# A change to a kernel

A Trainium2 kernel in raw Bass for eight cores. Each change is traced through the code before it is run; then its result is given, and at the end why.

## The inputs

From the reference program:

~~~python
kernel_name = 'mk_sandwich_d1_jaxref_1024_bd904d'
def setup_inputs(seed: int = 0):
    np.random.seed(seed)
    _w = jnp.asarray
    def _L0_attn_setup():
        import jax, jax.numpy as jnp
        import numpy as np
        B, N, E = (2, 2048, 1024)
        H, D = (16, 64)
        BASE = 10000.0
        EPS = 1e-05
        def _lrpe(x, offset=0):
            x = jax.nn.silu(x)
            b, n, h, d = x.shape
            inv_freq = BASE ** (-(jnp.arange(d // 2, dtype=jnp.float32) * 2.0) / d)
            pos = jnp.arange(n, dtype=jnp.float32) + offset
            ang = pos[:, None] * inv_freq[None, :]
            cos = jnp.cos(ang)[None, :, None, :].astype(x.dtype)
            sin = jnp.sin(ang)[None, :, None, :].astype(x.dtype)
            x1, x2 = (x[..., :d // 2], x[..., d // 2:])
            return jnp.concatenate([x1 * cos - x2 * sin, x1 * sin + x2 * cos], axis=-1)
        key = jax.random.key(seed)
        ks = jax.random.split(key, 8)
        std = 0.02
        return {'x': jax.random.normal(ks[0], (B, N, E), dtype=jnp.float32), 'Wq': jax.random.normal(ks[1], (E, E), dtype=jnp.float32) * std, 'Wk': jax.random.normal(ks[2], (E, E), dtype=jnp.float32) * std, 'Wv': jax.random.normal(ks[3], (E, E), dtype=jnp.float32) * std, 'Wo': jax.random.normal(ks[4], (E, E), dtype=jnp.float32) * std, 'Wg1': jax.random.normal(ks[5], (E, D), dtype=jnp.float32) * std, 'Wg2': jax.random.normal(ks[6], (D, E), dtype=jnp.float32) * std, 'gamma': jnp.ones((E,), dtype=jnp.float32), 'beta': jnp.zeros((E,), dtype=jnp.float32)}
    _L0_attn_in = _L0_attn_setup()
    def _L0_ffn_setup():
        import jax, jax.numpy as jnp
        import numpy as np
        B, F, D, H, E, K = (4, 2048, 1024, 2048, 8, 2)
        key = jax.random.key(seed)
        ks = jax.random.split(key, 9)
        sc = lambda k, shape, fan_in: jax.random.normal(k, shape, jnp.float32) * fan_in ** (-0.5)
        return {'x': jax.random.normal(ks[0], (B, F, D), jnp.float32), 'rw1': sc(ks[1], (D, D), D), 'rb1': jnp.zeros((D,), jnp.float32), 'rw2': sc(ks[2], (D, E), D), 'rb2': jnp.zeros((E,), jnp.float32), 'ew1': sc(ks[3], (E, D, H), D), 'eb1': jnp.zeros((E, H), jnp.float32), 'ew2': sc(ks[4], (E, H, D), H), 'eb2': jnp.zeros((E, D), jnp.float32)}
    _L0_ffn_in = _L0_ffn_setup()
    _d = {
        "L0_attn_x": _L0_attn_in["x"],
        "L0_attn_Wq": _L0_attn_in["Wq"],
        "L0_attn_Wk": _L0_attn_in["Wk"],
        "L0_attn_Wv": _L0_attn_in["Wv"],
        "L0_attn_Wo": _L0_attn_in["Wo"],
        "L0_attn_Wg1": _L0_attn_in["Wg1"],
        "L0_attn_Wg2": _L0_attn_in["Wg2"],
        "L0_attn_gamma": _L0_attn_in["gamma"],
        "L0_attn_beta": _L0_attn_in["beta"],
        "L0_ffn_rw1": _L0_ffn_in["rw1"],
        "L0_ffn_rb1": _L0_ffn_in["rb1"],
        "L0_ffn_rw2": _L0_ffn_in["rw2"],
        "L0_ffn_rb2": _L0_ffn_in["rb2"],
        "L0_ffn_ew1": _L0_ffn_in["ew1"],
        "L0_ffn_eb1": _L0_ffn_in["eb1"],
        "L0_ffn_ew2": _L0_ffn_in["ew2"],
        "L0_ffn_eb2": _L0_ffn_in["eb2"],
    }
    _x0 = _d["L0_attn_x"]
    _d["L0_attn_x"] = jax.random.normal(jax.random.fold_in(jax.random.key(seed), 1), (8, 4096, 1024), dtype=_x0.dtype)
    del _x0
    return _d
~~~

## The kernel

This version passes the check below. Parts that the changes do not touch are left out, as marked.

~~~python
import numpy as np
import ml_dtypes
from contextlib import ExitStack
import concourse.bass as bass
import concourse.mybir as mybir
from concourse.bass_utils import run_bass_kernel_spmd
F32 = mybir.dt.float32
BF16 = mybir.dt.bfloat16
U32 = mybir.dt.uint32
AF = mybir.ActivationFunctionType
ALU = mybir.AluOpType
AX = mybir.AxisListType
NB, NTOK, E = 8, 4096, 1024
H, D = 16, 64
C = 128
NCH = NTOK // C
KT = E // 128
NEXP, DH = 8, 2048
KT2 = DH // 128
EPS = 1e-5
RBASE = 10000.0
UNIT = 128
TB = 2 * UNIT
NPAIR, NSINGLE = 32, 7
NBLK = NPAIR + NSINGLE
NEVEN = 20
FIRST1 = 25
NCOL = 2 * NEVEN
NPAD = TB
NROW = NEXP * NTOK + NBLK * TB
NIT = NCH + 3
GROUPS = [(4 * g, 4) for g in range(7)] + [(28, 3), (31, 1)]
NG = len(GROUPS)
NX = 7
NT = 3
NL = 8
NY = 12
SKIP = 4096
# ... lines 39 to 51 left out
class Steps:
    def __init__(self, eng, sem):
        self.eng, self.sem, self.n = eng, sem, 0
    def done(self, inst):
        inst.then_inc(self.sem, 1)
        self.n += 1
    def wait(self):
        self.eng.wait_ge(self.sem, self.n)
def transpose_order():
    uses = [("ln", 0)]
    for i in range(NIT):
        for kind, c in (("t", i - 3), ("o", i - 2), ("ln", i + 1), ("q", i), ("k", i)):
            if 0 <= c < NCH and (kind, c) != ("ln", 0):
                uses.append((kind, c))
    return {use: n + 1 for n, use in enumerate(uses)}
def group_of(c):
    return next(g for g, (first, n) in enumerate(GROUPS) if first <= c < first + n)
def r1_tiles(i):
    if i < 6:
        return None, ()
    if i >= NCH:
        return 6 + i - NCH, range(4 if i == NCH else 0, KT)
    m = (i - 6) % 4 * 2
    return (i - 6) // 4, (m, m + 1)
def logits_group(i):
    if i > NCH:
        return 6 + i - NCH - 1
    return (i - 10) // 4 if i >= 10 and (i - 10) % 4 == 0 else None
def ranks_group(i):
    return (i - 11) // 4 if i >= 11 and (i - 11) % 4 == 0 and i < NCH else None
def ranks_late(i):
    return 6 + i - NCH - 1 if i > NCH else None
def count(n, buffers):
    return len(range(n, NCH, buffers))
def halves(b):
    return (1,) if b >= FIRST1 and b % 2 == 1 else (0, 1)
def upto(b):
    return sum(len(halves(n)) for n in range(b))
def nth(b, j):
    return upto(b) + halves(b).index(j) + 1
def pairs_upto(b):
    return sum(len(halves(n)) == 2 for n in range(b))
def user_of(b, j):
    return b - 1 if j in halves(b - 1) else b - 2
def sums_of(b, j):
    return j if len(halves(b)) == 2 else 0
def same_parity(b):
    return sum(len(halves(n)) for n in range(b % 2, b + 1, 2))
TR = transpose_order()
def build():
    nc = bass.Bass("TRN2", target_bir_lowering=False)
    dt = nc.dram_tensor
    x = dt("x", [NTOK, E], F32, kind="ExternalInput")
    Wq = dt("Wq", [E, E], F32, kind="ExternalInput")
    Wk = dt("Wk", [E, E], F32, kind="ExternalInput")
    Wv = dt("Wv", [E, E], F32, kind="ExternalInput")
    Wo = dt("Wo", [E, E], F32, kind="ExternalInput")
    Wg1 = dt("Wg1", [E, D], F32, kind="ExternalInput")
    Wg2 = dt("Wg2", [D, E], F32, kind="ExternalInput")
    gamma_fm = dt("gamma_fm", [128, KT], F32, kind="ExternalInput")
    beta_fm = dt("beta_fm", [128, KT], F32, kind="ExternalInput")
    rw1 = dt("rw1", [E, E], F32, kind="ExternalInput")
    rb1_fm = dt("rb1_fm", [128, KT], F32, kind="ExternalInput")
    rw2 = dt("rw2", [E, NEXP], F32, kind="ExternalInput")
    rb2_b = dt("rb2_b", [128, NEXP], F32, kind="ExternalInput")
    ew1 = dt("ew1", [NEXP * 128, KT * DH], F32, kind="ExternalInput")
    eb1_rows = dt("eb1_rows", [NEXP * 128, KT2], F32, kind="ExternalInput")
    ew2 = dt("ew2", [NEXP * 128, KT2 * E], F32, kind="ExternalInput")
    eb2 = dt("eb2", [NEXP, E], F32, kind="ExternalInput")
    cosr = dt("cosr", [C, NCH * 32], F32, kind="ExternalInput")
    sinr = dt("sinr", [C, NCH * 32], F32, kind="ExternalInput")
    triu_in = dt("triu", [C, C], F32, kind="ExternalInput")
    ltri_in = dt("ltri", [C, C], F32, kind="ExternalInput")
    ident_in = dt("ident", [C, C], F32, kind="ExternalInput")
    out = dt("out", [NTOK, E], F32, kind="ExternalOutput")
    x1s = dt("x1s", [NTOK, E], F32, kind="Internal")
    ts_ = dt("ts", [NTOK + NPAD, E], BF16, kind="Internal")
    ys = dt("ys", [NTOK + NPAD, E], F32, kind="Internal")
    slots = dt("slots", [NROW, 3], F32, kind="Internal")
    w1s = dt("w1s", [NEXP * 128, KT * DH], BF16, kind="Internal")
    w2s = dt("w2s", [NEXP * 128, KT2 * E], BF16, kind="Internal")
    with ExitStack() as ctx:
        def sb(name, shape, d):
            return ctx.enter_context(nc.sbuf_tensor(name, shape, d))
        def ps(name, shape, d):
            return ctx.enter_context(nc.psum_tensor(name, shape, d))
        def sem(name):
            return ctx.enter_context(nc.semaphore(name))
        half = KT * DH
        wA = sb("wA", [128, 2 * half], BF16)
        wB = sb("wB", [128, 2 * half], BF16)
        w1b = [wA[:, 0:half], wB[:, 0:half]]
        w2b = [wA[:, half:2 * half], wB[:, half:2 * half]]
        def square(w, n):
            return w[:, n * KT * E:(n + 1) * KT * E].rearrange("p (k n) -> p k n", k=KT)
# ... lines 147 to 154 left out
        def carver():
            taken = [0]
            def take(n, d=BF16):
                o, m = taken[0], n * (2 if d == F32 else 1)
                taken[0] = o + m
                v = scr[:, o:o + m]
                return v.bitcast(F32) if d == F32 else v
            return take
# ... lines 163 to 184 left out
        used = [0]
        def temp(n, d=F32):
            o = used[0]
            m = n if d == F32 else n // 2
            used[0] = o + m
            return room[:, o:o + m] if d == F32 else room[:, o:o + m].bitcast(d)
        cmp = temp(NEXP * 32, BF16).rearrange("p (x i) -> p x i", x=NEXP)
        nn = temp(2 * NEXP).rearrange("p (a x) -> p a x", a=2)
        Sn = temp(NEXP)
        cum = temp(2 * NEXP).rearrange("p (a x) -> p a x", a=2)
        wgt = temp(2 * NEXP).rearrange("p (a x) -> p a x", a=2)
        m1, qq = temp(1), temp(1)
        G = temp(2 * NCOL * 8, BF16).rearrange("p (a c x) -> p a c x", a=2, x=8)
        Gn = temp(2 * NCOL * 8, BF16).rearrange("p (a c x) -> p a c x", a=2, x=8)
        es = temp(2 * NCOL).rearrange("p (a c) -> p a c", a=2)
        ss = temp(2 * NCOL).rearrange("p (a c) -> p a c", a=2)
        isS, bey, ee, vv, tt, same, wf = [temp(NCOL) for _ in range(7)]
        fS = temp(8)
        take = carver()
        xg = [take(2 * E).rearrange("p (a n) -> p a n", a=2) for _ in range(2)]
        xT = [take(KT * TB).rearrange("p (k t) -> p k t", k=KT) for _ in range(2)]
        hT = take(KT2 * TB).rearrange("p (k t) -> p k t", k=KT2)
        yo = take(2 * E, F32).rearrange("p (a n) -> p a n", a=2)
        eb2b = [take(E, F32) for _ in range(2)]
        x1x = take(5 * E, F32).rearrange("p (a n) -> p a n", a=5)
        take = carver()
# ... lines 211 to 213 left out
        def x1_of(c):
            if c < 24:
                return x1h[c // 8][:, c % 8, :], c // 8
            return (x1x[:, c - 24, :], 3) if c < 29 else (x1l[:, c - 29, :], 4)
# ... lines 218 to 253 left out
        kk = sb("kk", [128, 2, NCOL], F32)
        rR = sb("rR", [128, NCOL], F32)
        oS = sb("oS", [128, 8], F32)
        pcol = sb("pcol", [128, 1], F32)
        ones8 = sb("ones8", [128, NEXP], F32)
        lidx = sb("lidx", [128, NCOL], U32)
        lidx1 = sb("lidx1", [128, 8], U32)
        eidx = sb("eidx", [128, NCOL], U32)
        bidx = sb("bidx", [128, NCOL], U32)
        widx = sb("widx", [128, NCOL], U32)
        lst = [sb(f"lst{i}", [128, 2, 3], F32) for i in range(NL)]
        eb1b = [sb(f"eb1b{i}", [128, KT2], F32) for i in range(4)]
        init = og[:, 0:768].rearrange("p (i c) -> p i c", c=3)
        zero = sb("zero", [128, E // 2], F32)
        zpad = rt
        pa = ps("pa", [128, 1024], F32)
        pb = ps("pb", [128, 1024], F32)
        pc = ps("pc", [128, 1024], F32)
        pT = ps("pT", [128, KT, C], BF16)
        pS = ps("pS", [128, 512], F32)
# ... lines 274 to 285 left out
        t_out = [sem(f"t_out{n}") for n in range(NT)]
        y_zero = sem("y_zero")
        cast0_out = [sem("cast0_out0"), sem("cast0_out1")]
        cast_out = sem("cast_out")
        list_out, pad_out = sem("list_out"), sem("pad_out")
# ... lines 291 to 317 left out
        w1_in = [sem("w1_in0"), sem("w1_in1")]
        w2_in = [sem("w2_in0"), sem("w2_in1")]
        w1_pre, w2_pre = sem("w1_pre"), sem("w2_pre")
# ... lines 321 to 329 left out
        def prog_sync(e):
# ... lines 331 to 349 left out
            e.dma_start(ts_[NTOK:NTOK + NPAD, :].rearrange("(p a) n -> p (a n)", a=2), zb
                        ).then_inc(pad_out, 16)
            for a in range(2):
                e.dma_start(ys[NTOK + a * 128:NTOK + (a + 1) * 128, :], zpad).then_inc(pad_out, 16)
            e.wait_ge(v_init, 3)
            e.wait_ge(wv_in, 16)
            for c in range(4, NX):
                e.dma_start(xb[c], x[c * C:(c + 1) * C, :]).then_inc(x_in[c], 16)
            for i in range(NIT):
                c = i - 3
                if c >= 0:
                    e.wait_ge(t_done, c + 1)
                    e.dma_start(ts_[c * C:(c + 1) * C, :], tb[c % NT]).then_inc(t_out[c % NT], 16)
                c = i - 2
                if 0 <= c < NCH:
# ... lines 365 to 375 left out
                if i == NCH:
                    e.wait_ge(cast0_out[0], 16)
                    e.wait_ge(k_mm, NCH)
                    e.dma_start(w1b[0], w1s[0:128, :]).then_inc(w1_pre, 16)
                if i == NIT - 1:
                    e.wait_ge(cast0_out[1], 16)
                    e.wait_ge(v_mm, NCH)
                    e.wait_ge(ao_mm, NCH)
                    e.dma_start(w2b[0], w2s[0:128, :]).then_inc(w2_pre, 16)
            for n in range(NX):
                e.wait_ge(x1_out[n], 16 * count(n, NX))
            x1v = x1s[:, :].rearrange("(c p) n -> p c n", p=C)
            e.wait_ge(h_mm, KT2 * (NBLK - 1))
            e.dma_start(x1x, x1v[:, 24:29, :]).then_inc(x1_in[3], 16)
            e.dma_start(x1h[0], x1v[:, 0:8, :]).then_inc(x1_in[0], 16)
            e.wait_ge(o_mm, upto(NBLK - 1))
            e.dma_start(x1h[1], x1v[:, 8:16, :]).then_inc(x1_in[1], 16)
            e.wait_ge(h_mm, KT2 * NBLK)
            e.dma_start(x1h[2], x1v[:, 16:24, :]).then_inc(x1_in[2], 16)
            e.wait_ge(y_add[0], 16 * NBLK)
# ... lines 396 to 403 left out
        def prog_gpsimd(e):
            def load(dst, src, signal):
                e.dma_start(dst, src[:, :].rearrange("(k p) n -> p k n", p=128)
                            ).then_inc(signal, 16)
            e.dma_start(identbf[:, :], ident_in[:, :]).then_inc(id_in, 16)
            load(Wq_bf, Wq, wq_in)
# ... lines 410 to 418 left out
            def rstd(kind, n, eps, nmr):
                e.wait_ge(mv_done[kind], n)
                step.done(e.tensor_scalar(ve[:, kind, 1:2], mv[:, kind, 1:2], eps, None, ALU.add))
                step.done(e.tensor_scalar(ve[:, kind, 0:1], mv[:, kind, 0:1], -1.0, None, ALU.mult))
                step.wait()
                step.done(e.tensor_tensor(rs[:, kind, 0:1], ve[:, kind, 1:2], mhalf[:, :], ALU.pow))
                step.wait()
                e.tensor_tensor(nmr, ve[:, kind, 0:1], rs[:, kind, 0:1], ALU.mult
                                ).then_inc(rs_done[kind], 1)
            step.done(e.memset(mhalf[:, :], -0.5))
            step.wait()
            rstd(X, 1, EPS, rs[:, X, 1:2])
            iu = init.bitcast(U32)
# ... lines 432 to 458 left out
            def scatter(c):
                g = group_of(c)
                if c == 0:
                    e.wait_ge(list_out, 32)
                    e.wait_ge(g_init, 17)
                if c == GROUPS[g][0]:
                    e.wait_ge(ridx_done, g + 1)
                    e.wait_ge(pay_done, g + 1)
                for k in range(2):
                    e.indirect_dma_start(
                        slots[:, :], bass.IndirectOffsetOnAxis(ridx[:, c, k:k + 1], 0),
                        pay[:, c, k, :], None).then_inc(slot_out, 16)
            for i in range(NIT):
                if i + 1 < NCH:
                    e.wait_ge(ln1_done, i + 1)
                    rstd(X, i + 2, EPS, rs[:, X, 1:2])
                if i % 2 == 0 and i < 4 * NEXP:
                    n = i // 4
                    rows = slice(n * 128, (n + 1) * 128)
                    signal = cast_out if n else cast0_out[i // 2 % 2]
                    if i % 4 == 0:
                        e.dma_start(w1s[rows, :], ew1[rows, :], max_dma_last_dim=8192
                                    ).then_inc(signal, 16)
                    else:
                        e.dma_start(w2s[rows, :], ew2[rows, :], max_dma_last_dim=8192
                                    ).then_inc(signal, 16)
                if 12 <= i < NCH:
                    scatter(i - 12)
                elif i in (NCH, NCH + 1):
                    for n in range(2):
                        scatter(20 + 2 * (i - NCH) + n)
                elif i == NIT - 1:
                    for c in range(24, 28):
                        scatter(c)
                c = i
# ... lines 494 to 520 left out
            for q in range(NCH // 2):
# ... lines 522 to 526 left out
                step.done(e.tensor_scalar(ve[:, k, 0], mv[:, k, 0], -1.0, None, ALU.mult))
                step.wait()
                step.done(e.tensor_tensor(rs[:, k, 0], ve[:, k, 1],
                                          mhalf[:, :].to_broadcast([128, 2]), ALU.pow))
                step.wait()
                step.done(e.tensor_tensor(ve[:, k, 0], ve[:, k, 0], rs[:, k, 0], ALU.mult))
                step.wait()
                e.tensor_tensor(rs[:, k, 1], ve[:, k, 0], nm3[:, 2 * q:2 * q + 2], ALU.add
                                ).then_inc(frs_done, 1)
        def blocks_gpsimd(e):
            last_row, last_token = e.to_reg(NEXP * 128 - 1), e.to_reg(NTOK + NPAD - 1)
            last_expert = e.to_reg(NEXP - 1)
            def list_in(b):
                if len(halves(b)) == 2:
                    e.indirect_dma_start(
                        lst[b % NL][:, :, :].rearrange("p a c -> p (a c)"), None,
                        slots[:, :].rearrange("(r a) c -> r (a c)", a=2),
                        bass.IndirectOffsetOnAxis(lidx[:, b:b + 1], 0)).then_inc(lst_in[b % NL], 16)
                else:
                    n = (b - FIRST1) // 2
                    e.indirect_dma_start(
                        lst[b % NL][:, 1, :], None, slots[:, :],
                        bass.IndirectOffsetOnAxis(lidx1[:, n:n + 1], 0)).then_inc(lst_in[b % NL], 16)
            def tokens_in(b):
                e.wait_ge(lst_in[b % NL], 16 * (b // NL + 1))
                ids = lst[b % NL][:, :, :].bitcast(U32)
                for j in halves(b):
                    e.indirect_dma_start(
                        xg[b % 2][:, j, :], None, ts_[:, :],
                        bass.IndirectOffsetOnAxis(ids[:, j, 0:1], 0)).then_inc(xg_in[b % 2], 16)
            def bias1_in(b):
                e.indirect_dma_start(
                    eb1b[b % 4][:, :], None, eb1_rows[:, :],
                    bass.IndirectOffsetOnAxis(eidx[:, b:b + 1], 0)).then_inc(eb1_in[b % 4], 16)
            def bias2_in(b):
                e.indirect_dma_start(
                    eb2b[b % 2], None, eb2[:, :],
                    bass.IndirectOffsetOnAxis(bidx[:, b:b + 1], 0),
                    bounds_check=last_expert, oob_is_err=False).then_inc(eb2_in[b % 2], 16)
            def weights_in(b, dst, table, signal):
                e.indirect_dma_start(
                    dst[b % 2], None, table[:, :],
                    bass.IndirectOffsetOnAxis(widx[:, b:b + 1], 0),
                    bounds_check=last_row, oob_is_err=False).then_inc(signal[b % 2], 16)
            e.wait_ge(table_done, 1)
            e.wait_ge(slot_out, 16 * 2 * NCH)
            for b in range(4):
                list_in(b)
            for b in range(2):
                bias1_in(b)
            e.wait_ge(pad_out, 48)
            for n in range(NT):
                e.wait_ge(t_out[n], 16 * count(n, NT))
            tokens_in(0)
            e.wait_ge(cast_out, 16 * 2 * (NEXP - 1))
            e.wait_ge(r1_mm, NG * KT)
            weights_in(1, w1b, w1s, w1_in)
            e.wait_ge(w1_pre, 16)
            weights_in(0, w1b, w1s, w1_in)
            tokens_in(1)
            e.wait_ge(w2_pre, 16)
            weights_in(0, w2b, w2s, w2_in)
            for n in range(NX):
                e.wait_ge(x1_out[n], 16 * count(n, NX))
            e.wait_ge(l_mm, NG)
            weights_in(1, w2b, w2s, w2_in)
            for b in range(2):
                bias2_in(b)
            e.wait_ge(y_zero, 16 * NCH)
            for b in range(NBLK):
                if b + 4 < NBLK:
                    list_in(b + 4)
                if b + 2 < NBLK:
                    if b >= 2:
                        e.wait_ge(h_ev, KT2 * (b - 1))
                    bias1_in(b + 2)
                    e.wait_ge(xt_mm, upto(b + 1))
                    e.wait_ge(base_done, upto(b + 1))
                    tokens_in(b + 2)
                    e.wait_ge(h_mm, KT2 * (b + 1))
                    weights_in(b + 2, w1b, w1s, w1_in)
                if b > 0:
                    e.wait_ge(y_add[0], 16 * b)
                    e.wait_ge(y_add[1], 16 * pairs_upto(b))
                ids = lst[b % NL][:, :, :].bitcast(U32)
                for j in halves(b):
                    n = sums_of(b, j)
                    e.wait_ge(o_ev, nth(b, j))
                    e.indirect_dma_start(
                        ys[:, :], bass.IndirectOffsetOnAxis(ids[:, j, 0:1], 0), yo[:, n, :], None,
                        bounds_check=last_token, compute_op=ALU.add).then_inc(y_add[n], 16)
                if b + 2 < NBLK:
                    weights_in(b + 2, w2b, w2s, w2_in)
                    bias2_in(b + 2)
        def prog_tensor(e):
            def transposes(src, kind, c):
                n = TR[(kind, c)]
                e.wait_ge(tr_ev, n - 1)
                for j in range(KT):
                    t = e.transpose(pT[:, j, :], src[:, j * 128:(j + 1) * 128], identbf[:, :])
                t.then_inc(tr_mm, 1)
            def project(dst, lhs, w, signal):
                for nh in range(2):
                    for k in range(KT):
                        m = e.matmul(dst[:, nh * 512:(nh + 1) * 512], lhs[:, k, :],
                                     w[:, k, nh * 512:(nh + 1) * 512],
                                     start=(k == 0), stop=(k == KT - 1))
                m.then_inc(signal, 1)
            def energies(c, a):
                for j in range(4):
                    tile = 4 * a + j
                    for par in range(2):
                        rows = slice(64 * par, 64 * par + 64)
                        col = par * 512 + j * 128
                        m = e.matmul(pa[:, col:col + 128], kT[rows, tile, :], qT[rows, tile, :],
                                     start=True, stop=True)
                m.then_inc(en_mm, 1)
# ... lines 644 to 804 left out
        def logits(e, g):
            e.wait_ge(l_ev, g)
            for s in range(GROUPS[g][1]):
                for k in range(KT):
                    mm = e.matmul(pl[:, s * NEXP:(s + 1) * NEXP], r1b[:, k, s * C:(s + 1) * C],
                                  rw2_bf[:, k, :], start=(k == 0), stop=(k == KT - 1))
            mm.then_inc(l_mm, 1)
        def ranks(e, g):
# ... lines 813 to 826 left out
            e.matmul(at, ones128[:, :], carry[:, :].unsqueeze(1).to_broadcast([128, n, NEXP]),
                     start=False, stop=True, skip_group_check=True).then_inc(rank_mm, 1)
        def blocks_tensor(e):
            e.wait_ge(x1_done, NCH)
            e.wait_ge(tr_ev, len(TR))
            e.wait_ge(sbf_done, 2 * NCH)
            for b in range(NBLK):
                if b == 0:
                    tokens_t(e, 0)
                    e.wait_ge(table_done, 1)
                if b == 0:
                    e.wait_ge(w1_pre, 16)
                e.wait_ge(w1_in[b % 2], 16 * (b // 2 + 1))
                e.wait_ge(xt_ev, upto(b + 1))
                if b > 0:
                    e.wait_ge(o_ev, nth(user_of(b, 0), 0))
                cols = slice(halves(b)[0] * C, TB)
                for m in range(KT2):
                    n = b * KT2 + m
                    if n >= 4:
                        e.wait_ge(h_ev, n - 3)
                    for k in range(KT):
                        mm = e.matmul(ph[m % 4][:, cols],
                                      w1b[b % 2][:, k * DH + m * 128:k * DH + (m + 1) * 128],
                                      xT[b % 2][:, k, cols], start=(k == 0), stop=(k == KT - 1))
                    mm.then_inc(h_mm, 1)
                if b + 1 < NBLK:
                    tokens_t(e, b + 1)
                if b == 0:
                    e.wait_ge(w2_pre, 16)
                e.wait_ge(w2_in[b % 2], 16 * (b // 2 + 1))
                e.wait_ge(h_ev, KT2 * (b + 1) - 2)
                for j in halves(b):
                    if b > 0 and j == 1:
                        e.wait_ge(o_ev, upto(b))
                    for nh in range(2):
                        for k in range(KT2):
                            if j == halves(b)[0] and nh == 0 and k == KT2 - 2:
                                e.wait_ge(h_ev, KT2 * (b + 1))
                            mm = e.matmul(po[j][:, nh * 512:(nh + 1) * 512],
                                          hT[:, k, j * C:(j + 1) * C],
# ... lines 868 to 870 left out
        def tokens_t(e, b):
            e.wait_ge(xg_in[b % 2], 16 * same_parity(b))
            for j in halves(b):
                if b > 0:
                    e.wait_ge(xt_ev, nth(user_of(b, j), j))
                for k in range(KT):
                    t = e.transpose(pt[j][:, k, :], xg[b % 2][:, j, k * 128:(k + 1) * 128],
                                    identbf[:, :])
                t.then_inc(xt_mm, 1)
        def prog_scalar(e):
            def norm(dst, src, kind, n, signal):
                e.wait_ge(rs_done[kind], n)
                e.activation(dst, src, AF.Identity, bias=rs[:, kind, 1:2], scale=rs[:, kind, 0:1]
                             ).then_inc(signal, 1)
            def evict_t(dst, kind, c):
                e.wait_ge(tr_mm, TR[(kind, c)])
                e.copy(dst, pT[:, :, :]).then_inc(tr_ev, 1)
            e.wait_ge(x_in[0], 16)
            norm(lnb, xb[0], X, 1, ln1_done)
            evict_t(ln1T, "ln", 0)
            tiles = 0
            for i in range(NIT):
                c = i - 3
                if c >= 0:
                    if c >= NT:
                        e.wait_ge(t_out[c % NT], 16 * (c // NT))
                        e.wait_ge(tr_mm, TR[("t", c - NT)])
                    norm(tb[c % NT], xb[c % NX], X1, c + 1, t_done)
                c = i - 2
# ... lines 900 to 988 left out
            for b in range(NBLK):
# ... lines 990 to 993 left out
                for m in range(KT2):
                    e.wait_ge(h_mm, b * KT2 + m + 1)
                    e.activation(hT[:, m, cols], ph[m % 4][:, cols], AF.Silu,
                                 bias=eb1b[b % 4][:, m:m + 1]).then_inc(h_ev, 1)
# ... lines 998 to 1009 left out
        def routed_s(e, g):
            e.wait_ge(dd_done, g + 1)
            e.wait_ge(pay_done, g)
            n = GROUPS[g][1]
            e.activation(dth[:, 0:n], dd[:, 0:n], AF.Tanh, scale=0.5).then_inc(dth_done, 1)
        def rope(e, step, src, rot, dst, c, signal):
            sv = src.rearrange("p (h a d) -> p h a d", h=H, a=2)
            rv = rot.rearrange("p (h a d) -> p h a d", h=H, a=2)
# ... lines 1018 to 1022 left out
            s32 = src.rearrange("p (g d) -> p g d", d=32)
            step.wait()
            step.done(e.tensor_tensor(
                s32, s32, cosb[:, c, :].unsqueeze(1).to_broadcast([128, 2 * H, 32]), ALU.mult))
            step.wait()
            for a, op in ((0, ALU.subtract), (1, ALU.add)):
                e.tensor_tensor(dv[:, :, a, :], sv[:, :, a, :], rv[:, :, a, :], op
                                ).then_inc(signal, 1)
        def prog_vector(e):
            step = Steps(e, v_step)
            def then(inst):
                step.done(inst)
                step.wait()
            def stats(src, kind, signal):
                for nh in range(2):
                    step.done(e.bn_stats(st[:, kind, nh, :], src[:, nh * 512:(nh + 1) * 512]))
                step.wait()
                e.bn_aggr(mv[:, kind, :], st[:, kind, :, :].rearrange("p a b -> p (a b)")
                          ).then_inc(signal, 1)
            def masks(c, a):
                e.wait_ge(en_mm, 2 * c + a + 1)
                for par in range(2):
                    e.tensor_tensor(eT[:, a, par, :, :],
                                    pa[:, par * 512:(par + 1) * 512].rearrange(
                                        "p (j t) -> p j t", j=4),
                                    trium[:, :].unsqueeze(1).to_broadcast([128, 4, C]), ALU.mult
                                    ).then_inc(mask_done, 1)
            def logits_ev(g):
                n = GROUPS[g][1]
                e.wait_ge(l_mm, g + 1)
                e.tensor_tensor(lsb[:, 0:n, :], pl[:, 0:n * NEXP].rearrange("p (s x) -> p s x", s=n),
                                rb2_sb[:, :].unsqueeze(1).to_broadcast([128, n, NEXP]), ALU.add
                                ).then_inc(l_ev, 1)
            def choices(g):
# ... lines 1057 to 1060 left out
                for s in range(n):
                    step.done(e.max(mx[:, s, :], lsb[:, s, :]))
                step.wait()
                for s in range(n):
                    step.done(e.max_index(ix[:, s, :], mx[:, s, :], lsb[:, s, :]))
                e.wait_ge(dth_done, g)
                e.tensor_tensor(dd[:, 0:n], mx[:, 0:n, 0], mx[:, 0:n, 1], ALU.subtract
                                ).then_inc(dd_done, 1)
                step.wait()
                then(e.tensor_copy(ixf[:, 0:n, :], ix[:, 0:n, 0:2]))
                for k in range(2):
# ... lines 1072 to 1074 left out
                if g > 0:
                    e.wait_ge(rank_mm, g)
                    step.done(e.tensor_tensor(carry[:, :], carry[:, :], Ms[:, :], ALU.add))
                step.wait()
                e.tensor_tensor(Mb[:, 0:n, :], oh[:, 0, 0:n, :], oh[:, 1, 0:n, :], ALU.add
                                ).then_inc(m_done, 1)
# ... lines 1081 to 1083 left out
            def ranks_ev(g):
                n = GROUPS[g][1]
                e.wait_ge(rank_mm, g + 1)
                e.tensor_tensor(tmp[:, 0:n, :], prk[:, 0:n * NEXP].rearrange("p (s x) -> p s x", s=n),
                                base8[:, 0:n, :], ALU.add).then_inc(rank_ev, 1)
            def places(g):
# ... lines 1090 to 1097 left out
                for k in range(2):
                    step.done(e.tensor_tensor(prod[:, k, 0:n, :], oh[:, k, 0:n, :], tmp[:, 0:n, :],
                                              ALU.mult))
                step.wait()
                for k in range(2):
                    step.done(e.reduce_sum(rf[:, 0:n, k], prod[:, k, 0:n, :], axis=AX.X))
                step.wait()
                e.tensor_copy(ridx[:, cs, :], rf[:, 0:n, :]).then_inc(ridx_done, 1)
            def block_table():
# ... lines 1107 to 1127 left out
                for a in range(2):
                    step.done(e.tensor_tensor(
                        G[:, a, :, 0:7], kk[:, a, :].unsqueeze(2).to_broadcast([128, NCOL, 7]),
                        cum[:, a, 0:7].unsqueeze(1).to_broadcast([128, NCOL, 7]), ALU.is_ge))
                step.wait()
                for a in range(2):
                    step.done(e.reduce_sum(es[:, a, :], G[:, a, :, 0:7], axis=AX.X))
                    step.done(e.tensor_tensor(
                        Gn[:, a, :, 0:7], G[:, a, :, 0:7],
                        wgt[:, a, 0:7].unsqueeze(1).to_broadcast([128, NCOL, 7]), ALU.mult))
                step.wait()
                for a in range(2):
                    step.done(e.reduce_sum(ss[:, a, :], Gn[:, a, :, 0:7], axis=AX.X))
                then(e.tensor_tensor(ee, es[:, 1, :], es[:, 0, :], ALU.subtract))
                step.done(e.tensor_tensor(ee, ee, isS, ALU.mult))
                step.done(e.tensor_tensor(vv, kk[:, 0, :], ss[:, 0, :], ALU.subtract))
                then(e.scalar_tensor_tensor(tt, ss[:, 1, :], nn[:, 1, 0:1], kk[:, 0, :], ALU.add,
                                            ALU.subtract))
                step.done(e.tensor_tensor(ee, ee, es[:, 0, :], ALU.add))
                then(e.tensor_tensor(tt, tt, ss[:, 0, :], ALU.add))
                one = lambda t: t.rearrange("p (i a) -> p a i", a=2)[:, 1, FIRST1 // 2:NEVEN]
                step.done(e.tensor_tensor(tt, tt, isS, ALU.mult))
                step.done(e.tensor_tensor(fS, one(bey), oS[:, :], ALU.subtract))
                step.done(e.tensor_scalar(wf, ee, 128.0, pcol[:, :], ALU.mult, ALU.add))
                step.done(e.tensor_scalar(same[:, 0:1], ee[:, 0:1], 0.0, None, ALU.is_equal))
                step.done(e.memset(same[:, 1:2], 0.0))
                then(e.tensor_tensor(same[:, 2:NCOL], ee[:, 2:NCOL], ee[:, 0:NCOL - 2],
                                     ALU.is_equal))
                step.done(e.tensor_tensor(vv, vv, tt, ALU.add))
                step.done(e.tensor_tensor(fS, fS, one(isS), ALU.mult))
                step.done(e.tensor_copy(eidx[:, :], wf))
                step.done(e.scalar_tensor_tensor(widx[:, :], same, float(SKIP), wf,
                                                 ALU.mult, ALU.add))
                step.done(e.tensor_copy(bidx[:, 0:2], ee[:, 0:2]))
                then(e.scalar_tensor_tensor(bidx[:, 2:NCOL], same[:, 2:NCOL], float(SKIP),
                                            ee[:, 2:NCOL], ALU.mult, ALU.add))
                step.done(e.tensor_tensor(fS, fS, oS[:, :], ALU.add))
                then(e.scalar_tensor_tensor(tt, ee, float(NTOK // TB), vv, ALU.mult, ALU.add))
                step.done(e.tensor_scalar(lidx[:, :], tt, float(TB // 2), pcol[:, :],
                                          ALU.mult, ALU.add))
                then(e.scalar_tensor_tensor(fS, one(tt), 2.0, fS, ALU.mult, ALU.add))
                step.done(e.tensor_scalar(lidx1[:, :], fS, float(UNIT), pcol[:, :],
                                          ALU.mult, ALU.add))
                step.wait()
                e.engine_nop().then_inc(table_done, 1)
            def tokens_ev(b):
                if b >= 2:
                    e.wait_ge(h_mm, KT2 * (b - 1))
                for j in halves(b):
                    e.wait_ge(xt_mm, nth(b, j))
                    e.tensor_copy(xT[b % 2][:, :, j * C:(j + 1) * C], pt[j]).then_inc(xt_ev, 1)
            def blocks():
                for b in range(NBLK):
# ... lines 1181 to 1184 left out
                    for j in halves(b):
# ... lines 1186 to 1188 left out
                        if b > 0:
                            e.wait_ge(y_add[sums_of(b, j)], 16 * (pairs_upto(b) if j and
                                                                  sums_of(b, j) else b))
                        then(e.tensor_scalar(sums, eb2b[b % 2], lst[b % NL][:, j, 1:2], None,
# ... lines 1193 to 1209 left out
            for i in range(NIT):
# ... lines 1211 to 1216 left out
                if c < NCH:
                    if c == 0:
                        e.wait_ge(tab_in, 32)
                        e.wait_ge(pad_out, 48)
                    e.wait_ge(q_silu, c + 1)
                    if c > 0:
# ... lines 1223 to 1280 left out
            e.wait_ge(rank_mm, NG)
            step.wait()
            e.tensor_tensor(carry[:, :], carry[:, :], Ms[:, :], ALU.add).then_inc(m_done, 1)
            block_table()
# ... lines 1285 to 1305 left out
_NC_CACHE = None
def _get_nc():
    global _NC_CACHE
    if _NC_CACHE is None:
        _NC_CACHE = build()
    return _NC_CACHE
def kernel(**inputs):
# ... lines 1313 to 1315 left out
    by_partition = lambda a: f32(a.reshape(NEXP, -1, 128, a.shape[2]).transpose(0, 2, 1, 3)
                                 .reshape(NEXP * 128, -1))
    base = {
        "Wq": g["L0_attn_Wq"], "Wk": g["L0_attn_Wk"], "Wv": g["L0_attn_Wv"],
        "Wo": g["L0_attn_Wo"], "Wg1": g["L0_attn_Wg1"], "Wg2": g["L0_attn_Wg2"],
        "gamma_fm": f32(g["L0_attn_gamma"].reshape(KT, 128).T),
        "beta_fm": f32(g["L0_attn_beta"].reshape(KT, 128).T),
        "rw1": g["L0_ffn_rw1"],
        "rb1_fm": f32(g["L0_ffn_rb1"].reshape(KT, 128).T),
        "rw2": g["L0_ffn_rw2"],
        "rb2_b": f32(np.broadcast_to(g["L0_ffn_rb2"], (128, NEXP))),
        "ew1": by_partition(g["L0_ffn_ew1"]),
        "eb1_rows": f32(g["L0_ffn_eb1"].reshape(NEXP, KT2, 128).transpose(0, 2, 1)
                        .reshape(NEXP * 128, KT2)),
        "ew2": by_partition(g["L0_ffn_ew2"]),
        "eb2": g["L0_ffn_eb2"],
        "cosr": cos_rep, "sinr": sin_rep, "triu": triu, "ident": ident,
        "ltri": np.triu(np.ones((C, C), dtype=np.float32), 1),
    }
    xfull = g["L0_attn_x"]
    in_maps = []
    for b in range(NB):
        m = dict(base)
        m["x"] = np.ascontiguousarray(xfull[b])
# ... lines 1340 to 1346 left out
~~~

## The check

Each version is built for the chip and then run in the instruction-level simulator with its race detector on. The run must end, and the outputs must be finite and agree with the reference within bounds. A version can fail by a data race, a semaphore race, a deadlock, NaN or inf, wrong values, a read of memory that it has not written, or a refusal by the build. The simulator fills memory that was never written with NaN and refuses most reads of bytes that still belong to an earlier tile.

## Change 1, to the kernel above

~~~diff
--- before.py
+++ after.py
@@ -26,6 +26,8 @@
 NEVEN = 20
 FIRST1 = 25
 NCOL = 2 * NEVEN
+NCAST = 6
+NF32 = NCOL
 NPAD = TB
 NROW = NEXP * NTOK + NBLK * TB
 NIT = NCH + 3
@@ -95,6 +97,8 @@
     return b - 1 if j in halves(b - 1) else b - 2
 def sums_of(b, j):
     return j if len(halves(b)) == 2 else 0
+def fetches(b):
+    return sum(3 if n < NF32 else 1 for n in range(b % 2, b + 1, 2))
 def same_parity(b):
     return sum(len(halves(n)) for n in range(b % 2, b + 1, 2))
 TR = transpose_order()
@@ -114,9 +118,9 @@
     rb1_fm = dt("rb1_fm", [128, KT], F32, kind="ExternalInput")
     rw2 = dt("rw2", [E, NEXP], F32, kind="ExternalInput")
     rb2_b = dt("rb2_b", [128, NEXP], F32, kind="ExternalInput")
-    ew1 = dt("ew1", [NEXP * 128, KT * DH], F32, kind="ExternalInput")
+    ew1 = dt("ew1", [NEXP * 128 * 2, KT * DH // 2], F32, kind="ExternalInput")
     eb1_rows = dt("eb1_rows", [NEXP * 128, KT2], F32, kind="ExternalInput")
-    ew2 = dt("ew2", [NEXP * 128, KT2 * E], F32, kind="ExternalInput")
+    ew2 = dt("ew2", [NEXP * 128 * 2, KT2 * E // 2], F32, kind="ExternalInput")
     eb2 = dt("eb2", [NEXP, E], F32, kind="ExternalInput")
     cosr = dt("cosr", [C, NCH * 32], F32, kind="ExternalInput")
     sinr = dt("sinr", [C, NCH * 32], F32, kind="ExternalInput")
@@ -128,8 +132,8 @@
     ts_ = dt("ts", [NTOK + NPAD, E], BF16, kind="Internal")
     ys = dt("ys", [NTOK + NPAD, E], F32, kind="Internal")
     slots = dt("slots", [NROW, 3], F32, kind="Internal")
-    w1s = dt("w1s", [NEXP * 128, KT * DH], BF16, kind="Internal")
-    w2s = dt("w2s", [NEXP * 128, KT2 * E], BF16, kind="Internal")
+    w1s = dt("w1s", [NCAST * 128, KT * DH], BF16, kind="Internal")
+    w2s = dt("w2s", [NCAST * 128, KT2 * E], BF16, kind="Internal")
     with ExitStack() as ctx:
         def sb(name, shape, d):
             return ctx.enter_context(nc.sbuf_tensor(name, shape, d))
@@ -198,7 +202,7 @@
         Gn = temp(2 * NCOL * 8, BF16).rearrange("p (a c x) -> p a c x", a=2, x=8)
         es = temp(2 * NCOL).rearrange("p (a c) -> p a c", a=2)
         ss = temp(2 * NCOL).rearrange("p (a c) -> p a c", a=2)
-        isS, bey, ee, vv, tt, same, wf = [temp(NCOL) for _ in range(7)]
+        isS, bey, ee, vv, tt, same, wf, raw, skip, wk = [temp(NCOL) for _ in range(10)]
         fS = temp(8)
         take = carver()
         xg = [take(2 * E).rearrange("p (a n) -> p a n", a=2) for _ in range(2)]
@@ -261,6 +265,7 @@
         eidx = sb("eidx", [128, NCOL], U32)
         bidx = sb("bidx", [128, NCOL], U32)
         widx = sb("widx", [128, NCOL], U32)
+        widx32 = sb("widx32", [128, 2, NF32], U32)
         lst = [sb(f"lst{i}", [128, 2, 3], F32) for i in range(NL)]
         eb1b = [sb(f"eb1b{i}", [128, KT2], F32) for i in range(4)]
         init = og[:, 0:768].rearrange("p (i c) -> p i c", c=3)
@@ -472,16 +477,13 @@
                 if i + 1 < NCH:
                     e.wait_ge(ln1_done, i + 1)
                     rstd(X, i + 2, EPS, rs[:, X, 1:2])
-                if i % 2 == 0 and i < 4 * NEXP:
-                    n = i // 4
-                    rows = slice(n * 128, (n + 1) * 128)
-                    signal = cast_out if n else cast0_out[i // 2 % 2]
-                    if i % 4 == 0:
-                        e.dma_start(w1s[rows, :], ew1[rows, :], max_dma_last_dim=8192
-                                    ).then_inc(signal, 16)
-                    else:
-                        e.dma_start(w2s[rows, :], ew2[rows, :], max_dma_last_dim=8192
-                                    ).then_inc(signal, 16)
+                for n in range(2 * NCAST):
+                    if n * NCH // (2 * NCAST) == i:
+                        rows = slice(n // 2 * 128, (n // 2 + 1) * 128)
+                        dst, src = ((w1s, ew1), (w2s, ew2))[n % 2]
+                        e.dma_start(dst[rows, :], src[:, :].rearrange("(r q) n -> r (q n)", q=2)[rows, :],
+                                    max_dma_last_dim=8192
+                                    ).then_inc(cast_out if n >= 2 else cast0_out[n], 16)
                 if 12 <= i < NCH:
                     scatter(i - 12)
                 elif i in (NCH, NCH + 1):
@@ -534,7 +536,7 @@
                 e.tensor_tensor(rs[:, k, 1], ve[:, k, 0], nm3[:, 2 * q:2 * q + 2], ALU.add
                                 ).then_inc(frs_done, 1)
         def blocks_gpsimd(e):
-            last_row, last_token = e.to_reg(NEXP * 128 - 1), e.to_reg(NTOK + NPAD - 1)
+            last_row, last_token = e.to_reg(NCAST * 128 - 1), e.to_reg(NTOK + NPAD - 1)
             last_expert = e.to_reg(NEXP - 1)
             def list_in(b):
                 if len(halves(b)) == 2:
@@ -563,35 +565,51 @@
                     eb2b[b % 2], None, eb2[:, :],
                     bass.IndirectOffsetOnAxis(bidx[:, b:b + 1], 0),
                     bounds_check=last_expert, oob_is_err=False).then_inc(eb2_in[b % 2], 16)
+            last_half, last_cast = e.to_reg(NEXP * 128 * 2 - 1), e.to_reg(NCAST * 128 - 1)
             def weights_in(b, dst, table, signal):
                 e.indirect_dma_start(
-                    dst[b % 2], None, table[:, :],
+                    dst[b % 2], None, table[0:NCAST * 128, :] if b < NF32 else table[:, :],
                     bass.IndirectOffsetOnAxis(widx[:, b:b + 1], 0),
-                    bounds_check=last_row, oob_is_err=False).then_inc(signal[b % 2], 16)
+                    bounds_check=last_cast if b < NF32 else last_row, oob_is_err=False).then_inc(signal[b % 2], 16)
+            def other_in(b, dst, source, signal):
+                if b >= NF32:
+                    return
+                e.wait_ge(signal[b % 2], 16 * (fetches(b) - 2))
+                for q in range(2):
+                    e.indirect_dma_start(
+                        dst[b % 2][:, q * half // 2:(q + 1) * half // 2], None, source[:, :],
+                        bass.IndirectOffsetOnAxis(widx32[:, q, b:b + 1], 0),
+                        bounds_check=last_half, oob_is_err=False).then_inc(signal[b % 2], 16)
             e.wait_ge(table_done, 1)
             e.wait_ge(slot_out, 16 * 2 * NCH)
-            for b in range(4):
+            for b in range(2):
                 list_in(b)
+            for n in range(NT):
+                e.wait_ge(t_out[n], 16 * count(n, NT))
+            e.wait_ge(pad_out, 48)
+            tokens_in(0)
             for b in range(2):
                 bias1_in(b)
-            e.wait_ge(pad_out, 48)
-            for n in range(NT):
-                e.wait_ge(t_out[n], 16 * count(n, NT))
-            tokens_in(0)
-            e.wait_ge(cast_out, 16 * 2 * (NEXP - 1))
+            for b in range(2, 4):
+                list_in(b)
+            e.wait_ge(cast_out, 16 * (2 * NCAST - 2))
+            e.wait_ge(w1_pre, 16)
+            weights_in(0, w1b, w1s, w1_in)
+            e.wait_ge(w2_pre, 16)
+            weights_in(0, w2b, w2s, w2_in)
+            other_in(0, w1b, ew1, w1_in)
+            other_in(0, w2b, ew2, w2_in)
             e.wait_ge(r1_mm, NG * KT)
             weights_in(1, w1b, w1s, w1_in)
-            e.wait_ge(w1_pre, 16)
-            weights_in(0, w1b, w1s, w1_in)
             tokens_in(1)
-            e.wait_ge(w2_pre, 16)
-            weights_in(0, w2b, w2s, w2_in)
             for n in range(NX):
                 e.wait_ge(x1_out[n], 16 * count(n, NX))
             e.wait_ge(l_mm, NG)
             weights_in(1, w2b, w2s, w2_in)
             for b in range(2):
                 bias2_in(b)
+            other_in(1, w1b, ew1, w1_in)
+            other_in(1, w2b, ew2, w2_in)
             e.wait_ge(y_zero, 16 * NCH)
             for b in range(NBLK):
                 if b + 4 < NBLK:
@@ -605,6 +623,7 @@
                     tokens_in(b + 2)
                     e.wait_ge(h_mm, KT2 * (b + 1))
                     weights_in(b + 2, w1b, w1s, w1_in)
+                    other_in(b + 2, w1b, ew1, w1_in)
                 if b > 0:
                     e.wait_ge(y_add[0], 16 * b)
                     e.wait_ge(y_add[1], 16 * pairs_upto(b))
@@ -618,6 +637,7 @@
                 if b + 2 < NBLK:
                     weights_in(b + 2, w2b, w2s, w2_in)
                     bias2_in(b + 2)
+                    other_in(b + 2, w2b, ew2, w2_in)
         def prog_tensor(e):
             def transposes(src, kind, c):
                 n = TR[(kind, c)]
@@ -836,7 +856,7 @@
                     e.wait_ge(table_done, 1)
                 if b == 0:
                     e.wait_ge(w1_pre, 16)
-                e.wait_ge(w1_in[b % 2], 16 * (b // 2 + 1))
+                e.wait_ge(w1_in[b % 2], 16 * fetches(b))
                 e.wait_ge(xt_ev, upto(b + 1))
                 if b > 0:
                     e.wait_ge(o_ev, nth(user_of(b, 0), 0))
@@ -854,7 +874,7 @@
                     tokens_t(e, b + 1)
                 if b == 0:
                     e.wait_ge(w2_pre, 16)
-                e.wait_ge(w2_in[b % 2], 16 * (b // 2 + 1))
+                e.wait_ge(w2_in[b % 2], 16 * fetches(b))
                 e.wait_ge(h_ev, KT2 * (b + 1) - 2)
                 for j in halves(b):
                     if b > 0 and j == 1:
@@ -1148,6 +1168,7 @@
                 one = lambda t: t.rearrange("p (i a) -> p a i", a=2)[:, 1, FIRST1 // 2:NEVEN]
                 step.done(e.tensor_tensor(tt, tt, isS, ALU.mult))
                 step.done(e.tensor_tensor(fS, one(bey), oS[:, :], ALU.subtract))
+                step.done(e.tensor_scalar(raw, ee, NCAST - 0.5, None, ALU.is_ge))
                 step.done(e.tensor_scalar(wf, ee, 128.0, pcol[:, :], ALU.mult, ALU.add))
                 step.done(e.tensor_scalar(same[:, 0:1], ee[:, 0:1], 0.0, None, ALU.is_equal))
                 step.done(e.memset(same[:, 1:2], 0.0))
@@ -1156,8 +1177,19 @@
                 step.done(e.tensor_tensor(vv, vv, tt, ALU.add))
                 step.done(e.tensor_tensor(fS, fS, one(isS), ALU.mult))
                 step.done(e.tensor_copy(eidx[:, :], wf))
-                step.done(e.scalar_tensor_tensor(widx[:, :], same, float(SKIP), wf,
-                                                 ALU.mult, ALU.add))
+                step.done(e.tensor_copy(skip[:, 0:NCOL], same))
+                step.wait()
+                step.done(e.tensor_tensor(skip[:, 0:NF32], same[:, 0:NF32], raw[:, 0:NF32], ALU.max))
+                step.wait()
+                then(e.scalar_tensor_tensor(widx[:, :], skip, float(SKIP), wf,
+                                            ALU.mult, ALU.add))
+                then(e.tensor_tensor(skip[:, 0:NF32], same[:, 0:NF32], skip[:, 0:NF32],
+                                     ALU.subtract))
+                then(e.scalar_tensor_tensor(wk[:, 0:NF32], skip[:, 0:NF32], float(SKIP),
+                                            wf[:, 0:NF32], ALU.mult, ALU.add))
+                for q in range(2):
+                    step.done(e.tensor_scalar(widx32[:, q, :], wk[:, 0:NF32], 2.0,
+                                              2.0 * SKIP + q, ALU.mult, ALU.add))
                 step.done(e.tensor_copy(bidx[:, 0:2], ee[:, 0:2]))
                 then(e.scalar_tensor_tensor(bidx[:, 2:NCOL], same[:, 2:NCOL], float(SKIP),
                                             ee[:, 2:NCOL], ALU.mult, ALU.add))
@@ -1324,10 +1356,10 @@
         "rb1_fm": f32(g["L0_ffn_rb1"].reshape(KT, 128).T),
         "rw2": g["L0_ffn_rw2"],
         "rb2_b": f32(np.broadcast_to(g["L0_ffn_rb2"], (128, NEXP))),
-        "ew1": by_partition(g["L0_ffn_ew1"]),
+        "ew1": by_partition(g["L0_ffn_ew1"]).reshape(NEXP * 128 * 2, -1),
         "eb1_rows": f32(g["L0_ffn_eb1"].reshape(NEXP, KT2, 128).transpose(0, 2, 1)
                         .reshape(NEXP * 128, KT2)),
-        "ew2": by_partition(g["L0_ffn_ew2"]),
+        "ew2": by_partition(g["L0_ffn_ew2"]).reshape(NEXP * 128 * 2, -1),
         "eb2": g["L0_ffn_eb2"],
         "cosr": cos_rep, "sinr": sin_rep, "triu": triu, "ident": ident,
         "ltri": np.triu(np.ones((C, C), dtype=np.float32), 1),
~~~

### Trace

1. Inventory in diff order.
 - Constants `NCAST = 6`, `NF32 = NCOL` (40); helper `fetches(b)`.
 - `ew1`/`ew2` become [2048, 8192] F32; `w1s`/`w2s` shrink to 768 rows.
 - `raw, skip, wk` are added to `room`; `widx32` [128, 2, 40] U32 is added to SBUF.
 - The Pool casts go from 16 to 12, with new trip numbers.
 - `weights_in` gets a limit of 767; the new `other_in` gathers F32 halves into the same weight buffers and adds to `w1_in`/`w2_in`.
 - The Pool start-up is reordered; `other_in` enters the block loop.
 - TensorE waits use `fetches(b)`.
 - `block_table` computes `raw`, `skip`, `widx`, `wk`, `widx32`.
 - The host reshapes `ew1` and `ew2`.

2. Space. `temp` use before: 128+16+8+16+16+2+320+320+80+80+280+8 = 1274 F32 columns; after, 1394. The width of `room` is in left-out lines, so whether 1394 fits, and what aliases its tail, cannot be decided here. `widx32` adds 320 bytes per partition; the SBUF total cannot be formed.

3. Casts. `n * 32 // 12` for n = 0..11 gives 0, 2, 5, 8, 10, 13, 16, 18, 21, 24, 26, 29. Every value is below NIT = 35 and each n fires once. n = 0 and 1 signal `cast0_out[0]` and `[1]`, for w1s and w2s rows 0:128, as the sync waits expect. n = 2..11 are ten DMAs on `cast_out`, total 160; the wait is 16*(12-2) = 160, met only when all have finished. Source `"(r q) n -> r (q n)"` gives back the [1024, 16384] rows and `rows` ends at 768. The Trainium skill ties a cast during DMA to GpSimd, where these are issued.

4. Is every index right? For expert ee and partition p, wf = 128*ee + p.
 - same 0, ee 3: raw 0, skip 0, widx = 384+p, loaded from w1s. wk = wf, so widx32 = 2wf + 8192 + q, above 2047 and dropped.
 - same 0, ee 6: raw 1, skip 1, widx = 4864+p, above 767 and dropped. The subtraction gives -1, wk = wf - 4096, widx32 = 2wf + q, from 1536 to 2047 at ee 7.
 - same 1, either raw: skip 1, widx dropped; the difference is 0, so widx32 is dropped too. The buffer keeps block b-2's expert.
 - Column 0 with ee 0 has same 1 and relies on the preload of rows 0:128; column 1 has same 0.
 All numbers are small integers, exact in F32, and none is negative at the U32 output. Exactly one source fills the buffer unless it is held.

5. Do the halves hold the right data? Row 2r+q of the reshaped host array is columns q*8192 to (q+1)*8192 of row r. The destination is `q * half // 2`, with half = 16384: columns 0:8192 and 8192:16384. Counts match at 8192 elements, F32 to BF16, on the Pool queue. The source run is 32 KiB, equal to the earlier 16384 BF16 row. Both bounds registers match their tables: 767 and 2047. `b < NF32` holds for b = 0..38, so every block makes three fetches.

6. Vector hazards. `raw` reads `ee` after the `then` on `tt` has waited for the final addition. The `then` on `same[:, 2:NCOL]` waits for `raw`, `wf` and `same`. The copy to `skip` is waited, then the max is waited, then `widx`, the subtraction and `wk` are each `then`. The subtraction reads and writes `skip` at identical addresses, elementwise. The two `widx32` writes are waited by the following `then` on `bidx` and lie before `table_done`. Pool waits `table_done` before using them. Ordered.

7. Can a wait on `w1_in` be met by the wrong increments? Block 0: fetches 3. `weights_in(0)` brings the count to 16; `other_in(0)` waits 16*(3-2) = 16, with only that DMA issued, then issues two; TensorE waits 48, the total issued. Block 2: fetches 6; `weights_in` comes after `h_mm` >= 16*(0+1), so TensorE has passed its wait for 48. The next wait is 16*4 = 64, with exactly 64 issued, then 96. Block 38 (twentieth even): fetches 60, gate 928, final 960. The intermediate values from the two concurrent halves satisfy no printed wait early, because TensorE needs the full total. For `w2_in`, the next fetch comes after Pool waits `o_ev` for each half of b, hence after block b's second matmuls and their wait. Closed.

8. Write-after-write on the weight buffers. `other_in` writes the region that `weights_in` addressed, but waits for its completion; the two halves are disjoint. Reads of the former contents ended before `weights_in`, by `h_mm` or `o_ev`. Ordered.

9. Start-up. `weights_in(0)` now runs before `r1_mm`. Could it overwrite a live projection weight? `w1_pre` already writes all of `w1b[0]` after `k_mm`, and `w2_pre` all of `w2b[0]` after `v_mm` and `ao_mm`; Pool waits on each first. Block 1's writes keep the `r1_mm` and `l_mm`/`x1_out` waits. Reads of w1s and w2s rows 0:128 are covered transitively: sync waited `cast0_out` before issuing the preload. The other rows have `cast_out`. `tokens_in(0)` keeps `t_out`, `pad_out` and the list wait; lists 2 and 3 and the biases move later but still precede their users, which wait on `lst_in` or `eb1_in`.

10. Deadlock? The printed waits in the trips before `w1_pre`/`w2_pre` on sync are `cast0_out`, `k_mm`, `v_mm`, `ao_mm` and per-trip outputs, fed by work that the Pool trips have already served; parts of sync, TensorE and ScalarE are left out. `other_in` waits only for a DMA already issued by Pool. In the loop, that wait precedes `y_add` and `o_ev` but needs no later engine step. No cycle is visible; the per-block TensorE waits receive all three fetches for both tables, blocks 0 and 1 included.

11. Weighing. The riskiest access is the F32 gather landing on a buffer that the BF16 gather also targets; it is closed by `e.wait_ge(signal[b % 2], 16 * (fetches(b) - 2))` and by the complementary skip arithmetic. The remaining doubt is the unprinted size of `room`, and SBUF space. No fault follows from the printed lines, so the forecast is a pass.

Verdict before the run: it passes the check (chance of passing: 81 in 100).

### Result

The version passed the check. It also gave the right result on a Trainium2 chip.

## Why change 1 passed

A near version failed with a data race:

~~~text
RaceCondition: Single-core race (core 0)
WRITE(wA) without proper synchronization with prior op WRITE(wA) that updates w1_in0 to 16, but this WRITE only waited on w1_in0 >= 0. Both are SDMA packets (numbered per (queue, engine) ring, over the whole run, in the order their producers registered them): prior is packets on SWDGE queue 0 (qPoolDynamic) engines 0,1,2,3,4,5,6,7,8,9,10,11,12,13,14,15 (#94 on engine 0); current is packets on SWDGE queue 0 (qPoolDynamic) engines 0,1,2,3,4,5,6,7,8,9,10,11,12,13,14,15 (#95 on engine 0): same ring (engine 0), but no packet from #94 up to (not including) #95 carries DMB or WB, and a bit on the lat [cut]
[cut]
~~~

From that version to this one (the hunks that bear on the fault; 3 others are left out):

~~~diff
--- before.py
+++ after.py
@@ -566,16 +566,19 @@
                     bass.IndirectOffsetOnAxis(bidx[:, b:b + 1], 0),
                     bounds_check=last_expert, oob_is_err=False).then_inc(eb2_in[b % 2], 16)
-            last_half = e.to_reg(NEXP * 128 * 2 - 1)
-            def weights_in(b, dst, table, source, signal):
+            last_half, last_cast = e.to_reg(NEXP * 128 * 2 - 1), e.to_reg(NCAST * 128 - 1)
+            def weights_in(b, dst, table, signal):
                 e.indirect_dma_start(
-                    dst[b % 2], None, table[:, :],
+                    dst[b % 2], None, table[0:NCAST * 128, :] if b < NF32 else table[:, :],
                     bass.IndirectOffsetOnAxis(widx[:, b:b + 1], 0),
-                    bounds_check=last_row, oob_is_err=False).then_inc(signal[b % 2], 16)
-                if b < NF32:
-                    for q in range(2):
-                        e.indirect_dma_start(
-                            dst[b % 2][:, q * half // 2:(q + 1) * half // 2], None, source[:, :],
-                            bass.IndirectOffsetOnAxis(widx32[:, q, b:b + 1], 0),
-                            bounds_check=last_half, oob_is_err=False).then_inc(signal[b % 2], 16)
+                    bounds_check=last_cast if b < NF32 else last_row, oob_is_err=False).then_inc(signal[b % 2], 16)
+            def other_in(b, dst, source, signal):
+                if b >= NF32:
+                    return
+                e.wait_ge(signal[b % 2], 16 * (fetches(b) - 2))
+                for q in range(2):
+                    e.indirect_dma_start(
+                        dst[b % 2][:, q * half // 2:(q + 1) * half // 2], None, source[:, :],
+                        bass.IndirectOffsetOnAxis(widx32[:, q, b:b + 1], 0),
+                        bounds_check=last_half, oob_is_err=False).then_inc(signal[b % 2], 16)
             e.wait_ge(table_done, 1)
             e.wait_ge(slot_out, 16 * 2 * NCH)
@@ -592,16 +595,20 @@
             e.wait_ge(cast_out, 16 * (2 * NCAST - 2))
             e.wait_ge(w1_pre, 16)
-            weights_in(0, w1b, w1s, ew1, w1_in)
+            weights_in(0, w1b, w1s, w1_in)
+            e.wait_ge(w2_pre, 16)
+            weights_in(0, w2b, w2s, w2_in)
+            other_in(0, w1b, ew1, w1_in)
+            other_in(0, w2b, ew2, w2_in)
             e.wait_ge(r1_mm, NG * KT)
-            weights_in(1, w1b, w1s, ew1, w1_in)
+            weights_in(1, w1b, w1s, w1_in)
             tokens_in(1)
-            e.wait_ge(w2_pre, 16)
-            weights_in(0, w2b, w2s, ew2, w2_in)
             for n in range(NX):
                 e.wait_ge(x1_out[n], 16 * count(n, NX))
             e.wait_ge(l_mm, NG)
-            weights_in(1, w2b, w2s, ew2, w2_in)
+            weights_in(1, w2b, w2s, w2_in)
             for b in range(2):
                 bias2_in(b)
+            other_in(1, w1b, ew1, w1_in)
+            other_in(1, w2b, ew2, w2_in)
             e.wait_ge(y_zero, 16 * NCH)
             for b in range(NBLK):
@@ -616,5 +623,6 @@
                     tokens_in(b + 2)
                     e.wait_ge(h_mm, KT2 * (b + 1))
-                    weights_in(b + 2, w1b, w1s, ew1, w1_in)
+                    weights_in(b + 2, w1b, w1s, w1_in)
+                    other_in(b + 2, w1b, ew1, w1_in)
                 if b > 0:
                     e.wait_ge(y_add[0], 16 * b)
@@ -628,6 +636,7 @@
                         bounds_check=last_token, compute_op=ALU.add).then_inc(y_add[n], 16)
                 if b + 2 < NBLK:
-                    weights_in(b + 2, w2b, w2s, ew2, w2_in)
+                    weights_in(b + 2, w2b, w2s, w2_in)
                     bias2_in(b + 2)
+                    other_in(b + 2, w2b, ew2, w2_in)
         def prog_tensor(e):
             def transposes(src, kind, c):
~~~

Since `NF32 = NCOL` covers all 39 blocks, each block fills each of its two weight buffers with three Pool gathers: one from the BF16 table, then two F32 halves that together cover the same columns. The sensitive place is the first half gather, which targets bytes that the table gather also targets.

In the near version `weights_in` issued all three back to back. Its run reported a WRITE(wA) against a prior WRITE(wA) "that updates w1_in0 to 16", where the later one "only waited on w1_in0 >= 0". The first increment on `w1_in0` comes from the table gather of `weights_in(0, w1b, w1s, ew1, w1_in)`, so that gather is the prior write. Both are on the Pool queue with adjacent numbers #94 and #95, so the later write is the half gather issued right after it.

The deciding rule comes from the Trainium skill's DMA page, and the message agrees: sharing a queue or ring does not order a DMA after an earlier DMA's write to the same bytes; the issuer's wait for that one's completion count does.

Here `other_in` does that with `e.wait_ge(signal[b % 2], 16 * (fetches(b) - 2))`: 16 for block 0, 64 for block 2, 928 for block 38. Each is the total issued on that semaphore up to then, so only full completion meets it. The two halves touch disjoint columns. The skip arithmetic makes at most one source land, but an index that is dropped is no completion count, and the near version, whose skip lines are not printed, was reported for the missing wait; whether it would corrupt on a chip is not run.

The trace in hindsight. Steps 7 and 8 decided it: the gate count equals everything issued, and the overlapping write waits for it. Step 10 is false in part: "In the loop, that wait precedes `y_add` and `o_ev`" holds for `other_in(b + 2, w1b, ew1, w1_in)` only; the call for `w2b` stands after both waits and after `bias2_in(b + 2)`. The conclusion survives, since both gates count only DMAs already issued. The other numbers recount correctly: 1274 and 1394 columns, 160 on `cast_out`, 4864+p, and 64, 928 and 960. Steps 2 and 10 rested partly on left-out lines (the width of `room`, parts of sync, TensorE and ScalarE). The pass settles those doubts: the build accepted the space, and the run ended with right values, on the chip too.

To carry over. When one buffer may be filled by either of two gathers chosen by out-of-bounds indices, check that the second waits for the first's full completion count; a shared queue did not satisfy the race detector here, and complementary indices are no substitute for that wait.
